# A change to a kernel

A Trainium2 kernel in raw Bass. Each change is traced through the code before it is run; then its result is given, and at the end why.

## The inputs

From the reference program:

~~~python
kernel_name = 'mk_conv_seq_d4_conv_nchw512_24daa1'
~~~

The reference program's inputs, by name, type and shape:

~~~text
x: float32 [2, 512, 32, 32]
L0_conv_bn1_g: float32 [512]
L0_conv_bn1_b: float32 [512]
L0_conv_bn2_g: float32 [512]
L0_conv_bn2_b: float32 [512]
L0_conv_qw: float32 [8, 64, 64]
L0_conv_kw: float32 [8, 64, 64]
L0_conv_vw: float32 [8, 64, 64]
L0_conv_out_w: float32 [512, 512]
L0_conv_out_b: float32 [512]
L0_conv_off_dw_w: float32 [64, 1, 6, 6]
L0_conv_off_dw_b: float32 [64]
L0_conv_off_pw_w: float32 [2, 64]
L0_conv_cpb_w1: float32 [2, 128]
L0_conv_cpb_b1: float32 [128]
L0_conv_cpb_w2: float32 [128, 128]
L0_conv_cpb_b2: float32 [128]
L0_conv_cpb_w3: float32 [128, 1]
L0_conv_cpb_b3: float32 [1]
L0_conv_mlp_w1: float32 [2048, 512]
L0_conv_mlp_b1: float32 [2048]
L0_conv_mlp_w2: float32 [512, 2048]
L0_conv_mlp_b2: float32 [512]
L1_conv_dw_w: float32 [256, 1, 3, 3]
L1_conv_dw_b: float32 [256]
L1_conv_pw_w: float32 [512, 256, 1, 1]
L1_conv_pw_b: float32 [512]
L1_conv_off_w: float32 [18, 512, 3, 3]
L1_conv_off_b: float32 [18]
L1_conv_dc_w: float32 [512, 512, 3, 3]
L1_conv_dc_b: float32 [512]
L1_conv_ln_g: float32 [512]
L1_conv_ln_b: float32 [512]
L1_conv_a_dw_w: float32 [256, 1, 3, 3]
L1_conv_a_dw_b: float32 [256]
L1_conv_a_pw_w: float32 [512, 256, 1, 1]
L1_conv_a_pw_b: float32 [512]
L2_conv_wq: float32 [64, 512]
L2_conv_bq: float32 [64]
L2_conv_wk: float32 [64, 512]
L2_conv_bk: float32 [64]
L2_conv_wv: float32 [512, 512]
L2_conv_bv: float32 [512]
L2_conv_gamma: float32 [1]
L3_conv_gn_scale: float32 [512]
L3_conv_gn_bias: float32 [512]
L3_conv_W_qkv: float32 [512, 1536]
L3_conv_b_qkv: float32 [1536]
L3_conv_W_out: float32 [512, 512]
L3_conv_b_out: float32 [512]
~~~

## The kernel

This version passes the check below. Parts that the changes do not touch are left out, as marked.

~~~python
from contextlib import ExitStack
import itertools
import math
import numpy as np
import concourse.bass as bass
from concourse import mybir
F32 = mybir.dt.float32
F32R = mybir.dt.float32r
BF16 = mybir.dt.bfloat16
I32 = mybir.dt.int32
U32 = mybir.dt.uint32
ALU = mybir.AluOpType
ACT = mybir.ActivationFunctionType
AX = mybir.AxisListType
P = 128
B, C, H, W = 2, 512, 32, 32
HW = H * W
TOK = B * HW
CT = C // P
NF = 512
NT = TOK // NF
GROUPS, DH = 8, 64
PAIRS = CT * B
NJ = 64
KPI = 16
HID = 4 * C
class Scope:
    used, held = [], ExitStack()
    def __init__(self, nc, stack, tag):
        self.nc, self.stack, self.tag = nc, stack, tag
    def sb(self, name, shape, dt=F32, side=None):
        return self.stack.enter_context(self.nc.sbuf_tensor(f"{self.tag}_{name}", shape, dt, side=side))
    def ps(self, name, shape):
        return self.stack.enter_context(self.nc.psum_tensor(f"{self.tag}_{name}", shape, F32))
    def sem(self, name):
        sem = Scope.held.enter_context(self.nc.semaphore(f"{self.tag}_{name}"))
        Scope.used.append(sem)
        return sem
# ... lines 39 to 44 left out
def layer0_sampling(nc, d, g):
    with ExitStack() as stack:
        s = Scope(nc, stack, "smp")
        Q, KBD, VBD, POS, PX, W1P = g["Q"], g["KBD"], g["VBD"], g["POS"], g["POSX"], g["W1P"]
        vec, ident = g["vec"], g["ident"]
        V = g["V"]
# ... lines 51 to 54 left out
        PR = H + 4
        QP = s.sb("qpad", [P, PAIRS * PR + 4, 4, W // 4 + 1])
        s1 = s.sb("s1", [P, CT])
        OFF = s.sb("off", [P, PAIRS * 9, 8])
# ... lines 59 to 64 left out
        KV = OFF[:].rearrange("p a x -> p (a x)")[:, 0:PAIRS * NJ].rearrange("p (a j) -> p a j", j=NJ)
# ... lines 66 to 71 left out
        pq = s.ps("pq", [P, 4, NF])
        pt = s.ps("pt", [P, 2, 4, P])
        pk = s.ps("pk", [P, PAIRS, NJ])
        po = s.ps("po", [P, NF])
        x_in = [s.sem(f"x_in{t}") for t in range(CT)]
        small_in, qw_in, w_in = s.sem("small_in"), s.sem("qw_in"), s.sem("w_in")
# ... lines 78 to 80 left out
        q_mm, q_ready, qp_ready = s.sem("q_mm"), s.sem("q_ready"), s.sem("qp_ready")
# ... lines 82 to 85 left out
        xt_mm, xt_ready = s.sem("xt_mm"), s.sem("xt_ready")
        kv_mm, kv_ready, k_mm, kbd_ready, v_mm, vbd_ready = (s.sem("kv_mm"), s.sem("kv_ready"), s.sem("k_mm"),
# ... lines 88 to 103 left out
        def _(sp):
# ... lines 105 to 111 left out
            for gh in range(2):
                rows = slice(gh * DH, gh * DH + DH)
# ... lines 114 to 118 left out
            for gh in range(2):
                rows = slice(gh * DH, gh * DH + DH)
# ... lines 121 to 134 left out
        def _(pool):
# ... lines 136 to 140 left out
            last = H + 1 + (PAIRS - 1) * PR
            rows = QP[:].rearrange("p h f i -> p h (f i)")
# ... lines 143 to 207 left out
        def _(act):
# ... lines 209 to 216 left out
            act.activation(OFG.rearrange("p (a j) -> p a j", j=NJ),
                           OFF[:].rearrange("p (a y) x -> p a (y x)", y=9)[:, :, 0:NJ], ACT.Gelu,
                           bias=V("off_dw_b")).then_inc(gelu_done, 1)
# ... lines 220 to 246 left out
        def _(v):
# ... lines 248 to 254 left out
            def queries(t):
                for n in range(NT):
                    b, half = divmod(n, 2)
                    row = (t * B + b) * PR + 1 + half * (NF // W)
                    v.wait_ge(q_ready, t * NT + n + 1)
                    columns = Q[:, t, n * NF:(n + 1) * NF].rearrange("p (h i f) -> p h f i", f=4, i=W // 4)
                    v.tensor_copy(QP[:, row:row + NF // W, 1:4, 0:W // 4], columns[:, :, 0:3, :]).then_inc(qp_ready, 1)
                    v.tensor_copy(QP[:, row:row + NF // W, 0, 1:W // 4 + 1], columns[:, :, 3, :]).then_inc(qp_ready, 1)
# ... lines 263 to 388 left out
def layer0_bias(nc, d, g):
    with ExitStack() as stack:
        s = Scope(nc, stack, "cpb")
        POS, POSX, W1P, V = g["POS"], g["POSX"], g["W1P"], g["V"]
# ... lines 393 to 398 left out
        RING = 8
# ... lines 400 to 408 left out
        w_in, split, win_zero, win_ready = s.sem("w_in"), s.sem("split"), s.sem("win_zero"), s.sem("win_ready")
# ... lines 410 to 437 left out
        def spread(eng, group, half):
            rows = NF // W
# ... lines 440 to 502 left out
        def _(pe):
            def layer1(quad):
                half, j, _ = quad_of(quad)
                for r in range(4):
                    rows = slice(32 * r, 32 * r + 32)
# ... lines 508 to 632 left out
def layer0_attention(nc, d, g):
    with ExitStack() as stack:
        s = Scope(nc, stack, "att")
        Q, KBD, VBD, AO, ident = g["Q"], g["KBD"], g["VBD"], g["AO"], g["ident"]
        NC = HW // P
# ... lines 638 to 640 left out
        AT = s.sb("at", [P, 2, HW])
        MX, SU = s.sb("mx", [P, 2, NC * 2]), s.sb("su", [P, 2, NC * 2])
        ps = s.ps("ps", [P, 2, NC, P])
        pa = s.ps("pa", [P, NC, P])
# ... lines 645 to 648 left out
        at_mm, at_ready, pv_mm, out_ready = s.sem("at_mm"), s.sem("at_ready"), s.sem("pv_mm"), s.sem("out_ready")
# ... lines 650 to 725 left out
        def _(act):
# ... lines 727 to 729 left out
            def outputs(a):
                for n in range(2):
                    act.wait_ge(pv_mm, 2 * a + n + 1)
                    act.copy(af[:, a * HW + n * NF:a * HW + (n + 1) * NF], pv[:, n, :]).then_inc(out_ready, 1)
# ... lines 734 to 746 left out
def layer0_mlp(nc, d, g):
    with ExitStack() as stack:
        s = Scope(nc, stack, "mlp")
        X, AO, WO, W1, W2, V = g["X"], g["AO"], g["WO"], g["W1"], g["W2"], g["V"]
        HT = HID // P
        RING = 6
# ... lines 753 to 759 left out
        ZERO = s.sb("zero", [P, C // 2])
        blank, borders = s.sem("blank"), s.sem("borders")
        py = s.ps("py", [P, CT, NF])
# ... lines 763 to 781 left out
        def _(sp):
            sp.wait_ge(blank, 1)
            HP = H + 4
# ... lines 785 to 796 left out
        def _(pe):
# ... lines 798 to 816 left out
            def first(n, m):
# ... lines 818 to 945 left out
def layer1(nc, d, g):
    with ExitStack() as stack:
        s = Scope(nc, stack, "dc")
        X, GATE, V, ident, WX = g["X"], g["GATE"], g["V"], g["ident"], g["X_AS_WEIGHTS"]
        HP = H + 4
        TAPS, K2 = 9, 2
        CHUNKS = HW // P
        S = NT * TAPS * 4
        SLOTS, GR, YR = 3, 5, 4
# ... lines 955 to 959 left out
        DH = s.sb("dh", [P, CT, TOK], F32R)
# ... lines 961 to 970 left out
        ONE, LJ = s.sb("one", [P, P], F32R), s.sb("lj", [P, C])
# ... lines 972 to 974 left out
        RS = s.sb("rs", [P, CT, B])
        OF = s.sb("of", [P, NF])
        OT = s.sb("ot", [P, NT, 18, 4])
        A = {n: s.sb(n, [P, S]) for n in ("py", "px", "fy", "fx", "gy", "gx")}
# ... lines 979 to 984 left out
        LM, LR, LN = (s.sb("lm", [P, NT, 4, 2]), s.sb("lr", [P, NT, 4]), s.sb("ln", [P, NT, 4]))
        py = s.ps("py4", [P, CT, NF])
        pn = s.ps("pn", [P, CT, NF])
# ... lines 988 to 994 left out
        in_a, w_in, grid_in, dcb_in = s.sem("in_a"), s.sem("w_in"), s.sem("grid_in"), s.sem("dcb_in")
# ... lines 996 to 1003 left out
        at, pooled, pool_dw, gate_mm, ga_ready, gsum, gate = (s.sem("at"), s.sem("pooled"), s.sem("pool_dw"),
# ... lines 1005 to 1011 left out
        part, sampled = s.sem("part"), s.sem("sampled")
        l_mean, l_var, l_std, l_rstd, l_shift, normed = (s.sem("l_mean"), s.sem("l_var"), s.sem("l_std"), s.sem("l_rstd"),
                                                         s.sem("l_shift"), s.sem("normed"))
        n_mm, sig, d_whole, gated, x_back, x_ready = (s.sem("n_mm"), s.sem("sig"), s.sem("d_whole"), s.sem("gated"),
                                                      [s.sem(f"x_back{n}") for n in range(NT)], s.sem("x_ready"))
# ... lines 1017 to 1022 left out
        def _(sp):
# ... lines 1024 to 1038 left out
            for i, (tap, b) in enumerate(ORDER):
                if tap >= SLOTS:
                    sp.wait_ge(sampled, (PLACE[tap - SLOTS, b] + 1) * CHUNKS)
                pixels = table[tap % SLOTS][b].rearrange("(y x) c -> y x c", x=HP)
# ... lines 1043 to 1092 left out
        def _(pe):
# ... lines 1094 to 1096 left out
            for half in range(2):
                for tap in range(TAPS):
                    ky, kx = divmod(tap, 3)
# ... lines 1100 to 1117 left out
            for k in range(CT):
                for tap in range(TAPS):
                    ky, kx = divmod(tap, 3)
# ... lines 1121 to 1138 left out
            for i, (tap, b) in enumerate(ORDER):
                pe.wait_ge(wh_ready, tap + 1)
                pe.wait_ge(wl_ready, tap + 1)
                for c in range(CHUNKS):
                    j = i * CHUNKS + c
                    pixels = slice(b * HW + c * P, b * HW + (c + 1) * P)
# ... lines 1145 to 1170 left out
        def _(act):
# ... lines 1172 to 1227 left out
            def deviations(n):
                act.activation(LR[:, n, :], LM[:, n, :, 1], ACT.Sqrt, scale=1.0 / C, bias=V("eps5")).then_inc(l_std, 1)
                act.wait_ge(l_shift, n + 1)
                for q in range(4):
                    act.activation(ACC[:, n * 4 + q, :], ACC[:, n * 4 + q, :], ACT.Identity, scale=LR[:, n, q:q + 1],
                                   bias=LN[:, n, q:q + 1]).then_inc(normed, 1)
# ... lines 1234 to 1263 left out
        def _(v):
            v.wait_ge(edged, 2)
            for i, (b, t) in enumerate(HALVES[:-1]):
                v.wait_ge(xp_ready, i + 1)
                o = DW[:, t, b * HW:(b + 1) * HW].rearrange("p (h w) -> p h w", h=H)
                for tap in range(TAPS):
                    ky, kx = divmod(tap, 3)
# ... lines 1271 to 1322 left out
            v.wait_ge(at, n)
            for a, name in enumerate("yx"):
                v.tensor_copy(A["f" + name][:], IY[:, a, :]).then_inc(at, 1)
            n += 2
            v.wait_ge(at, n)
            for name in "yx":
                v.tensor_tensor(A["g" + name][:], A["f" + name][:], A["p" + name][:], ALU.is_gt).then_inc(at, 1)
            n += 2
            v.wait_ge(at, n)
            for name in "yx":
                v.tensor_tensor(A["f" + name][:], A["f" + name][:], A["g" + name][:], ALU.subtract).then_inc(at, 1)
            n += 2
            v.wait_ge(at, n)
            for name in "yx":
                v.tensor_tensor(A["p" + name][:], A["p" + name][:], A["f" + name][:], ALU.subtract).then_inc(at, 1)
            v.scalar_tensor_tensor(A["fy"][:], A["fy"][:], float(HP), A["fx"][:], ALU.mult, ALU.add).then_inc(at, 1)
            n += 3
            v.wait_ge(at, n)
            v.tensor_tensor(A["fy"][:], A["fy"][:], GRID[:, 2, :], ALU.add).then_inc(at, 1)
            for name in "yx":
                v.tensor_scalar(A["g" + name][:], A["p" + name][:], -1.0, 1.0, ALU.mult, ALU.add).then_inc(at, 1)
            n += 3
            v.wait_ge(at, n)
            v.tensor_copy(IDX[:, 0, :], A["fy"][:]).then_inc(at, 1)
            v.tensor_scalar(IDX[:, 1, :], A["fy"][:], float(HP), None, ALU.add).then_inc(at, 1)
            n += 2
            v.wait_ge(at, n)
            v.sem_inc(idx_ready, 1)
            for k, (ny, nx) in enumerate((("gy", "gx"), ("gy", "px"), ("py", "gx"), ("py", "px"))):
                v.tensor_tensor(WT[:, k, :], A[ny][:], A[nx][:], ALU.mult).then_inc(at, 1)
            n += 4
            v.wait_ge(at, n)
# ... lines 1355 to 1361 left out
            def sample(u, tap, b, c):
# ... lines 1363 to 1366 left out
                for k in range(4):
                    if k:
                        v.wait_ge(part, u * 3 + k)
                    v.scalar_tensor_tensor(o, G[:, u % GR, k // 2, (k % 2) * C:(k % 2 + 1) * C], WT[:, k, col:col + 1],
                                           DCB[:] if tap == 0 and k == 0 else o, ALU.mult, ALU.add
                                           ).then_inc(part if k < 3 else sampled, 1)
            def shifts(n):
                v.wait_ge(l_std, n + 1)
                v.reciprocal(LR[:, n, :], LR[:, n, :]).then_inc(l_rstd, 1)
# ... lines 1376 to 1381 left out
            def output(n, m):
                cols = slice(n * NF, (n + 1) * NF)
                if m == 0:
                    v.wait_ge(x_back[n], 16)
                    v.wait_ge(gate, 1)
                v.wait_ge(gated, n * CT + m + 1)
                v.scalar_tensor_tensor(X[:, m, cols], OUT[:, m, :], GATE[:, m, n // 2:n // 2 + 1], X[:, m, cols],
                                       ALU.add, ALU.mult).then_inc(x_ready, 1)
            for i, (tap, b) in enumerate(ORDER):
                for c in range(CHUNKS):
# ... lines 1392 to 1398 left out
                    if i == len(ORDER) - 2:
                        (gated_part if c % 2 == 0 else output)(0, c // 2)
                    elif i == len(ORDER) - 1:
                        if c < CT:
                            gated_part(1, c)
                        if 0 < c <= CT:
                            output(1, c - 1)
            for m in range(CT):
                gated_part(2, m)
            for m in range(CT):
                output(2, m)
            shifts(3)
            for m in range(CT):
                gated_part(3, m)
            for m in range(CT):
                output(3, m)
def layer2(nc, d, g):
    with ExitStack() as stack:
        s = Scope(nc, stack, "lin")
# ... lines 1418 to 1485 stand in the diff
                    if i >= 2:
                        pe.wait_ge(xt_a if i % 2 == 0 else xt_v, i // 2)
                    for k in range(CT):
# ... lines 1489 to 1632 stand in the diff
        X, V = g["X"], g["V"]
        qk_parts, v_heads = g["qk_parts"], g["v_heads"]
        NC, HEADS, RING = HW // P, C // DH, 4
        BV, AVG = g["B_V"], g["GROUP_AVG"]
        HH, HL = s.sb("hh", [P, CT, TOK], F32R), s.sb("hl", [P, CT, TOK], F32R)
        WQH, WQL, WVH, WVL = g["W_PARTS"]
        FULL = s.sb("full", [P, CT, NF])
        ST = s.sb("st", [P, CT, NT, 6])
        MV, GM = s.sb("mv", [P, CT, B, 2]), s.sb("gm", [P, CT, B, 2])
        DV, RS, SH = s.sb("dv", [P, CT, B]), s.sb("rs", [P, CT, B]), s.sb("sh", [P, CT, B])
        R1, R2 = s.sb("r1", [P, RING, NF], F32R), s.sb("r2", [P, RING, NF], F32R)
        VE = s.sb("ve", [P, RING, C])
        pg = s.ps("pg", [P, 2, NF])
        pq = s.ps("pq", [P, RING, NF])
        pv = s.ps("pv", [P, 2, C])
        stats, mv_ready, avg_mm, step = (s.sem(n) for n in ("stats", "mv_ready", "avg_mm", "step"))
        std, full, hh_ready, hl_ready, qk_mm, r1_ready, r2_ready = (s.sem(n) for n in ("std", "full", "hh_ready", "hl_ready", "qk_mm", "r1_ready", "r2_ready"))
# ... lines 1650 to 1656 left out
        def _(sp):
            sp.dma_start(g["x_dram"], X[:].rearrange("p t n -> p (t n)")).then_inc(x_out, 16)
# ... lines 1659 to 1678 left out
        def _(pe):
# ... lines 1680 to 1699 left out
            with pe.Fori(0, NT) as n:
                col = bass.ds(n * NF, NF)
                for m in range(2 * CT):
# ... lines 1703 to 1707 left out
                    mm.then_inc(qk_mm, 1)
        @block.scalar
        def _(act):
            act.wait_ge(step, 4)
            act.activation(RS[:], DV[:], ACT.Sqrt, bias=V("eps6")).then_inc(std, 1)
            act.wait_ge(step, 8)
            for i in range(NT * CT):
# ... lines 1715 to 1717 left out
                act.activation(FULL[:, m, :], X[:, m, n * NF:(n + 1) * NF], ACT.Identity,
                               bias=SH[:, m, n // 2:n // 2 + 1], scale=RS[:, m, n // 2:n // 2 + 1]).then_inc(full, 1)
            with act.Fori(0, NT) as n:
                for m in range(2 * CT):
                    act.wait_ge(qk_mm, n * 2 * CT + m + 1)
                    act.wait_ge(part_out[m % RING], n * 32 * PER + 32 * (m // RING) + 16)
                    act.activation(R1[:, m % RING, :], pq[:, m % RING, :], ACT.Identity, bias=V("b_qk", m)).then_inc(r1_ready, 1)
# ... lines 1725 to 1774 left out
def layer3_attention(nc, d, g):
    with ExitStack() as stack:
        s = Scope(nc, stack, "sa")
        AO, ident = g["AO"], g["ident"]
        qk_parts, v_heads = g["qk_parts"], g["v_heads"]
        af = AO[:].rearrange("p t n -> p (t n)")
        NC = HW // P
        STEPS = 2 * NC
        UNITS = 2 * NC
        SLOTS = 3
# ... lines 1785 to 1794 left out
        MM = s.sb("mm", [P, 2, UNITS], F32R)
        MT = s.sb("mt", [2 * UNITS, 2, P], F32R)
        RC = s.sb("rc", [P, NF])
        ONE, ZERO = s.sb("one", [P, DH]), s.sb("zero", [2, HW])
        MXP = s.sb("mxp", [P, UNITS, 2])
        pa, pb = s.ps("pa", [P, 2, NF]), s.ps("pb", [P, 2, NF])
# ... lines 1801 to 1815 left out
        PIECES = 4
# ... lines 1817 to 1894 left out
        def _(pe):
            def first_pass(pair, n):
                u, c = divmod(n, NC)
                j, cols, out = pair % SLOTS, slice(c * P, (c + 1) * P), bank(pair, n)
                for half in range(2):
                    if maxima_taken(pair, n, half):
                        pe.wait_ge(max_done, maxima_taken(pair, n, half))
                    keys = slice(half * NF, (half + 1) * NF)
# ... lines 1903 to 1910 left out
            def second_pass(pair, u, c):
                half, k = divmod(c, NC)
                j, keys, cols = pair % SLOTS, slice(k * P, (k + 1) * P), slice(half * NF, (half + 1) * NF)
# ... lines 1914 to 1990 left out
        def _(v):
            def unit_max(pair, n):
# ... lines 1993 to 1996 left out
                else:
                    for half in range(2):
                        v.wait_ge(a_mm, (pair * UNITS + n) * 2 + half + 1)
                        v.tensor_reduce(MXP[:, n, half:half + 1], pa[:, half, :], AX.X, ALU.max).then_inc(max_done, 1)
            def maxima(pair):
# ... lines 2002 to 2010 left out
                v.tensor_tensor(MM[:, 1, :], MX[:], MM[:, 0, :].bitcast(F32), ALU.subtract).then_inc(m_step, 1)
            def invert(pair, half, piece):
# ... lines 2013 to 2018 left out
                v.reciprocal(RC[:, cols], psm[:, cols]).then_inc(rec_done, 1)
            def scale(pair, half):
                h = pair * 2 + half
                at = pair * HW + half * NF
                v.wait_ge(rec_done, (h + 1) * PIECES)
                v.wait_ge(pv_mm, h + 1)
                v.tensor_tensor(af[:, at:at + NF], po[:, half, :], RC[:], ALU.mult).then_inc(out_ready, 1)
# ... lines 2026 to 2045 left out
def layer3_project(nc, d, g, out):
    with ExitStack() as stack:
        s = Scope(nc, stack, "op")
        X, AO, V = g["X"], g["AO"], g["V"]
        WO = g["W_OUT"]
        py = s.ps("py", [P, 2 * CT, NF])
        y_mm, x_ready, stored = s.sem("y_mm"), s.sem("x_ready"), s.sem("stored")
# ... lines 2053 to 2056 left out
        def _(sp):
            sp.dma_start(X[:].rearrange("p t n -> p (t n)"), g["x_dram"]).then_inc(x_in, 16)
            for n in range(NT):
                b, half = divmod(n, 2)
                for m in range(CT):
                    sp.wait_ge(x_ready, n * CT + m + 1)
                    sp.dma_start(out.rearrange("b (t p) h w -> t p b (h w)", p=P)[m, :, b, half * NF:(half + 1) * NF],
                                 X[:, m, n * NF:(n + 1) * NF]).then_inc(stored, 16)
            sp.wait_ge(stored, 16 * NT * CT)
        @block.tensor
        def _(pe):
            for n in range(NT):
                for m in range(CT):
                    i = n * CT + m
                    if i >= BANKS:
                        pe.wait_ge(x_ready, i - BANKS + 1)
# ... lines 2073 to 2075 left out
                    mm.then_inc(y_mm, 1)
        @block.vector
        def _(v):
            v.wait_ge(x_in, 16)
            for n in range(NT):
                for m in range(CT):
                    i = n * CT + m
                    o = X[:, m, n * NF:(n + 1) * NF]
                    v.wait_ge(y_mm, i + 1)
                    v.scalar_tensor_tensor(o, py[:, i % BANKS, :], V("b_out", m), o, ALU.add, ALU.add).then_inc(x_ready, 1)
class Columns:
    def __init__(self):
        self.at, self.n, self.tile = {}, 0, None
    def add(self, name, width):
        self.at[name] = self.n
        self.n += width
    def __call__(self, name, col=0, n=1):
        return self.tile[:, self.at[name] + col:self.at[name] + col + n]
# ... lines 2094 to 2100 stand in the diff
                 ("eps5", 1), ("eps6", 1)]
def columns():
    c = Columns()
    for name, width in WEIGHT_COLUMNS + SHAPE_COLUMNS:
        c.add(name, width)
    return c
def shape_columns():
    f = np.float32
    p = np.arange(P)
    group, half, axis, term = p // 32, (p // 16) % 2, (p // 8) % 2, p % 8
    key = 8 * half + 4 * (term == 6) + group
    u_of = np.array([0, 1, 2, 0, 1, 0, 9, 9])
    w_of = np.array([0, 0, 0, 1, 1, 2, 0, 1])
    up, wp = u_of[term], w_of[term]
    one = ((term >= 6) & ~((axis == 1) & (term == 7))).astype(f)
    wp = np.where((axis == 1) & (term == 6), 2, wp)
    cols = [(-(p % W)).astype(f)[:, None],
            np.stack([-(4 * c + p // W) for c in range(8)], 1).astype(f),
            np.stack([wp == k for k in range(3)], 1).astype(f),
# ... lines 2120 to 2126 left out
            np.full((P, 1), 1e-5, f), np.full((P, 1), 1e-6, f)]
    return np.concatenate(cols, axis=1).astype(f)
def sample_grid():
    n, tap, q = (a.reshape(1, -1) for a in np.meshgrid(np.arange(NT), np.arange(9), np.arange(4), indexing="ij"))
    p = np.arange(P)[:, None]
    return np.stack([(n % 2) * (NF // W) + q * (P // W) + p // W + tap // 3 - 1, p % W + tap % 3 - 1 + 0 * n,
                     2 * (W + 4) + 2 + 0 * n + 0 * p], axis=1).astype(np.float32)
def lay_out(inputs):
    i = {k.replace("_conv", ""): np.asarray(v) for k, v in inputs.items()}
    col = lambda a: a.reshape(-1, P).T
    both = lambda a: np.concatenate([a, a], axis=0)
    taps = lambda a: a.reshape(-1, P, 9).transpose(1, 0, 2).reshape(P, -1)
    qkv = lambda a: a.reshape(-1, C // DH, 3, DH).transpose(0, 2, 1, 3).reshape(-1, 3 * C).squeeze()
    every = lambda a: np.broadcast_to(a.reshape(1, -1), (P, a.size))
    w = {"bn1_g": col(i["L0_bn1_g"]), "bn1_b": col(i["L0_bn1_b"]), "bn2_g": col(i["L0_bn2_g"]), "bn2_b": col(i["L0_bn2_b"]),
         "out_b": col(i["L0_out_b"]), "mlp_b1": col(i["L0_mlp_b1"]), "mlp_b2": col(i["L0_mlp_b2"]),
         "off_dw_b": both(i["L0_off_dw_b"].reshape(64, 1)), "off_dw_w": both(i["L0_off_dw_w"].reshape(64, 36)),
         "off_pw_w": both(i["L0_off_pw_w"].T), "cpb_b2": i["L0_cpb_b2"].reshape(P, 1), "cpb_w3": i["L0_cpb_w3"].reshape(P, 1),
         "cpb_b3": every(i["L0_cpb_b3"]), "cpb_w1": i["L0_cpb_w1"].T, "cpb_b1": i["L0_cpb_b1"].reshape(P, 1),
# ... lines 2146 to 2152 stand in the diff
    w1 = i["L0_cpb_w1"]
    w1rows = np.concatenate([np.concatenate([w1[a][None]] * 6 + [i["L0_cpb_b1"][None]] * 2) for _ in range(8) for a in (0, 1)])
    return {"x": i["x"], "vec": vec, "ident": np.eye(P, dtype=np.float32), "sample_grid": sample_grid(),
            "qwT": i["L0_qw"].transpose(0, 2, 1), "kwT": i["L0_kw"].transpose(0, 2, 1), "vwT": i["L0_vw"].transpose(0, 2, 1),
            "w1rows": w1rows, "cpb_w2": i["L0_cpb_w2"],
            "pw_wT": i["L1_pw_w"][:, :, 0, 0].T, "a_pw_wT": i["L1_a_pw_w"][:, :, 0, 0].T,
# ... lines 2159 to 2166 stand in the diff
            "out_wT": i["L0_out_w"].T, "mlp_w1T": i["L0_mlp_w1"].T, "mlp_w2T": i["L0_mlp_w2"].T}
def build(nc, d, out):
    next_lot()
    with ExitStack() as stack:
        s = Scope(nc, stack, "net")
        g = {"V": columns()}
        g["vec"] = g["V"].tile = s.sb("vec", [P, g["V"].n])
        g["ident"] = s.sb("ident", [P, P])
        with ExitStack() as room:
            g["X_AS_WEIGHTS"] = Scope(nc, room, "net").sb("conv_w", [P, 2, 2, CT, C], F32R)
        g["X"] = s.sb("x", [P, CT, TOK])
        with ExitStack() as l0:
            a = Scope(nc, l0, "l0")
            SPARE = 16
            g["bias_dram"] = nc.dram_tensor("bias_dram", (SPARE + GROUPS * B * NJ, HW), F32).ap()
            g["bias"] = g["bias_dram"][SPARE:, :]
            g["Q"] = a.sb("q", [P, CT, TOK])
            attention = ExitStack()
# ... lines 2185 to 2216 left out
        with ExitStack() as l3:
# ... lines 2218 to 2228 left out
            weights_in = g["weights_in"] = a.sem("weights_in")
            def prefetch_layer3(sp):
                for tile, src in ((g["GROUP_AVG"], d["group_avg"]), (g["B_V"], d["b_v_rows"]),
                                  (g["W_V"], d["w_vT"].rearrange("(k p) o -> p k o", p=P)),
                                  (g["W_QK"], d["w_qkT"].rearrange("(k p) o -> p k o", p=P))):
                    sp.dma_start(tile[:], src).then_inc(weights_in, 16)
            g["prefetch"], g["prefetch_done"] = prefetch_layer3, lambda sp: sp.wait_ge(weights_in, 64)
# ... lines 2236 to 2261 left out
~~~

## The check

Each version is built for the chip and then run in the instruction-level simulator with its race detector on. The run must end, and the outputs must be finite and agree with the reference within bounds. A version can fail by a data race, a semaphore race, a deadlock, NaN or inf, wrong values, a read of memory that it has not written, or a refusal by the build. The simulator fills memory that was never written with NaN and refuses most reads of bytes that still belong to an earlier tile.

## Change 1, to the kernel above

~~~diff
--- before.py
+++ after.py
@@ -1418,68 +1418,56 @@
         X, V, ident = g["X"], g["V"], g["ident"]
         D, NC = DH, HW // P
         PARAM = 10.0
-        WQ, WK = s.sb("wq", [P, CT, D]), s.sb("wk", [P, CT, D])
-        WV = s.sb("wv", [P, CT, C])
-        BK, BV = s.sb("bk", [P, D]), s.sb("bv", [D, C])
-        KT = s.sb("kt", [P, B, NC, D])
-        KM, KR = s.sb("km", [P, B, NC, D]), s.sb("kr", [P, B, NC, D])
-        QT = s.sb("qt", [D, NT, NF])
-        QM, QR = s.sb("qm", [D, NT, NF]), s.sb("qr", [D, NT, NF])
+        WQK = s.sb("wqk", [P, CT, 2, P])
+        WV, BV = s.sb("wv", [P, CT, C]), s.sb("bv", [P, C])
+        HI, LO, F = s.sb("hi", [P, NT, NF]), s.sb("lo", [P, NT, NF]), s.sb("f", [P, NT, NF])
         XT = s.sb("xt", [P, B, NC, C])
-        KX = s.sb("kx", [D, B, C])
-        KXT = s.sb("kxt", [P, B, CT, D])
-        KV = s.sb("kv", [D, B, C])
-        KS = s.sb("ks", [D, B])
-        KSB = s.sb("ksb", [D, B, D])
-        RN = s.sb("rn", [D, NT, NF])
-        QN = QM
+        KR = s.sb("kr", [P, NC, 2, D])
+        KX, KXT, KV = s.sb("kx", [P, C]), s.sb("kxt", [P, CT, P]), s.sb("kv", [P, B, C])
+        KS, KSB = s.sb("ks", [P, B]), s.sb("ksb", [P, B, D])
+        RN, QN = s.sb("rn", [P, NF]), s.sb("qn", [P, B, NF])
         ONE = s.sb("one", [P, 1])
-        pq, pk = s.ps("pq", [D, NF]), s.ps("pk", [P, NC, D])
-        px, pa = s.ps("px", [P, 2, C]), s.ps("pa", [P, 2, NF])
-        pkx, pks = s.ps("pkx", [D, C]), s.ps("pks", [D, NF])
+        pq, px = s.ps("pq", [P, 2, NF]), s.ps("px", [P, 2, C])
+        pk, pkx = s.ps("pk", [P, NC, D]), s.ps("pkx", [P, C])
+        pks, pn = s.ps("pks", [P, NF]), s.ps("pn", [P, NF])
+        pa = pq
         weights_in = g["weights_in"]
-        w_in, one, q_mm, q_raw, k_mm, k_raw = (s.sem("w_in"), s.sem("one"), s.sem("q_mm"), s.sem("q_raw"),
-                                               s.sem("k_mm"), s.sem("k_raw"))
-        q_low, q_high, q_exp, q_ready = s.sem("q_low"), s.sem("q_high"), s.sem("q_exp"), s.sem("q_ready")
-        k_low, k_high, k_exp, k_ready = s.sem("k_low"), s.sem("k_high"), s.sem("k_exp"), s.sem("k_ready")
+        wqk_in, w_in, one = s.sem("wqk_in"), s.sem("w_in"), s.sem("one")
+        qk_mm, lo_min, hi_ready, lo_exp, f_ready = (s.sem(n) for n in ("qk_mm", "lo_min", "hi_ready", "lo_exp", "f_ready"))
         xt_mm, xt_a, xt_v = s.sem("xt_mm"), s.sem("xt_a"), s.sem("xt_v")
-        kx_mm, kx_ready, ks_ready, kxt_mm, kxt_ready, kv_mm, kv_ready, ksb_ready = (
-            s.sem(n) for n in ("kx_mm", "kx_ready", "ks_ready", "kxt_mm", "kxt_ready", "kv_mm", "kv_ready", "ksb_ready"))
+        k_mm, kr_a, kr_v, kx_mm, kx_ready, ks_ready, ksb_ready, kxt_mm, kxt_ready, kv_mm, kv_ready = (
+            s.sem(n) for n in ("k_mm", "kr_a", "kr_v", "kx_mm", "kx_ready", "ks_ready", "ksb_ready", "kxt_mm", "kxt_ready",
+                               "kv_mm", "kv_ready"))
         n_mm, rn_ready, qn_ready, at_mm, x_ready = (s.sem(n) for n in ("n_mm", "rn_ready", "qn_ready", "at_mm", "x_ready"))
-        norms = [pq[:], pk[0:D].rearrange("p c d -> p (c d)")]
         split_h, split_l = s.sem("split_h"), s.sem("split_l")
         block = s.block()
         PIECES = ([(g["W_V"][:, k, :], g["W_PARTS"][2][:, k, :], g["W_PARTS"][3][:, k, :]) for k in range(CT)] +
                   [(g["W_QK"][:, k, c:c + NF], g["W_PARTS"][0][:, k, c:c + NF], g["W_PARTS"][1][:, k, c:c + NF])
                    for k in range(CT) for c in (0, NF)])
+        def of_queries(n):
+            return slice(0, D) if n % 2 == 0 else slice(D, P)
+        def of_keys(n):
+            return slice(D, P) if n % 2 == 0 else slice(0, D)
         @block.sync
         def _(sp):
-            sp.dma_start(WQ[:], d["wqT"].rearrange("(k p) o -> p k o", p=P)).then_inc(w_in, 16)
-            sp.dma_start(WK[:], d["wkT"].rearrange("(k p) o -> p k o", p=P)).then_inc(w_in, 16)
+            sp.dma_start(WQK[:], d["wqkT"].rearrange("(k p) a o -> p k a o", p=P)).then_inc(wqk_in, 16)
             sp.dma_start(WV[:], d["wvT"].rearrange("(k p) o -> p k o", p=P)).then_inc(w_in, 16)
-            sp.dma_start(BK[:], d["bk_rows"]).then_inc(w_in, 16)
             sp.dma_start(BV[:], d["bv_rows"]).then_inc(w_in, 16)
             g["prefetch"](sp)
             for sem in g["spent"]:
                 sp.sem_clear(sem)
-            sp.wait_ge(w_in, 80)
+            sp.wait_ge(wqk_in, 16)
+            sp.wait_ge(w_in, 32)
             g["prefetch_done"](sp)
         @block.tensor
         def _(pe):
-            def queries(n):
-                if n:
-                    pe.wait_ge(q_raw, n)
+            def queries_keys(n):
+                if n >= 2:
+                    pe.wait_ge(hi_ready, n - 1)
                 for k in range(CT):
-                    mm = pe.matmul(pq[:], WQ[:, k, :], X[:, k, n * NF:(n + 1) * NF], start=(k == 0), stop=(k == CT - 1))
-                mm.then_inc(q_mm, 1)
-            def keys(b):
-                if b:
-                    pe.wait_ge(k_raw, b)
-                for c in range(NC):
-                    at = b * HW + c * P
-                    for k in range(CT):
-                        mm = pe.matmul(pk[:, c, :], X[:, k, at:at + P], WK[:, k, :], start=(k == 0), stop=(k == CT - 1))
-                mm.then_inc(k_mm, 1)
+                    mm = pe.matmul(pq[:, n % 2, :], WQK[:, k, n % 2, :], X[:, k, n * NF:(n + 1) * NF],
+                                   start=(k == 0), stop=(k == CT - 1))
+                mm.then_inc(qk_mm, 1)
             def pixels(b):
                 for c in range(NC):
                     i = b * NC + c
@@ -1489,144 +1477,196 @@
                         mm = pe.transpose(px[:, i % 2, k * P:(k + 1) * P], X[:, k, b * HW + c * P:b * HW + (c + 1) * P],
                                           ident[:])
                     mm.then_inc(xt_mm, 1)
+            def keys(b):
+                if b:
+                    pe.wait_ge(kr_a, b)
+                for n in range(2 * b, 2 * b + 2):
+                    pe.wait_ge(f_ready, n + 1)
+                    rows = of_keys(n)
+                    for c in range(NC // 2):
+                        mm = pe.transpose(pk[:, n % 2 * NC // 2 + c, :], F[rows, n, c * P:(c + 1) * P], ident[rows, rows])
+                mm.then_inc(k_mm, 1)
             def key_products(b):
-                pe.wait_ge(k_ready, b + 1)
+                pe.wait_ge(kr_v, b + 1)
                 pe.wait_ge(xt_a, (b + 1) * NC // 2)
                 pe.wait_ge(xt_v, (b + 1) * NC // 2)
                 if b:
                     pe.wait_ge(kv_ready, b)
                     pe.wait_ge(ks_ready, b)
                 for c in range(NC):
-                    pe.matmul(pkx[:], KR[:, b, c, :], XT[:, b, c, :], start=(c == 0), stop=(c == NC - 1))
+                    pe.matmul(pks[:, 0:1], KR[:, c].rearrange("p a d -> p (a d)"), ONE[:], start=(c == 0), stop=(c == NC - 1))
                 for c in range(NC):
-                    mm = pe.matmul(pks[:, 0:1], KR[:, b, c, :], ONE[:], start=(c == 0), stop=(c == NC - 1))
+                    mm = pe.matmul(pkx[:], KR[:, c].rearrange("p a d -> p (a d)"), XT[:, b, c, :],
+                                   start=(c == 0), stop=(c == NC - 1))
                 mm.then_inc(kx_mm, 1)
             def key_values(b):
                 pe.wait_ge(kx_ready, b + 1)
+                if b:
+                    pe.wait_ge(kxt_ready, b)
+                else:
+                    pe.wait_ge(xt_a, B * NC // 2)
                 for k in range(CT):
-                    mm = pe.transpose(px[:, 0, k * D:(k + 1) * D], KX[:, b, k * P:(k + 1) * P], ident[0:D, 0:D])
+                    mm = pe.transpose(px[:, 0, k * P:(k + 1) * P], KX[:, k * P:(k + 1) * P], ident[:])
                 mm.then_inc(kxt_mm, 1)
                 pe.wait_ge(kxt_ready, b + 1)
                 for k in range(CT):
-                    mm = pe.matmul(pkx[:], KXT[:, b, k, :], WV[:, k, :], start=(k == 0), stop=(k == CT - 1))
+                    mm = pe.matmul(pkx[:], KXT[:, k, :], WV[:, k, :], start=(k == 0), stop=(k == CT - 1))
                 mm.then_inc(kv_mm, 1)
-            def outputs(b):
+            def norms(b):
                 pe.wait_ge(ksb_ready, b + 1)
+                if b:
+                    pe.wait_ge(rn_ready, b)
                 for n in range(2 * b, 2 * b + 2):
-                    pe.wait_ge(q_ready, n + 1)
-                    if n >= 2:
-                        pe.wait_ge(rn_ready, n - 1)
-                    pe.matmul(norms[n % 2], KSB[:, b, :], QR[:, n, :], start=True, stop=True).then_inc(n_mm, 1)
+                    rows = of_queries(n)
+                    mm = pe.matmul(pn[rows, :], KSB[rows, b, :], F[rows, n, :], start=True, stop=True)
+                mm.then_inc(n_mm, 1)
+            def outputs(b, first, last):
                 pe.wait_ge(kv_ready, b + 1)
-                for n in range(2 * b, 2 * b + 2):
+                for i in range(b * 2 * CT + first, b * 2 * CT + last):
+                    n, m = divmod(i, CT)
+                    rows = of_queries(n)
                     pe.wait_ge(qn_ready, n + 1)
-                    for m in range(CT):
-                        i = n * CT + m
-                        if i >= 2:
-                            pe.wait_ge(x_ready, i - 1)
-                        pe.matmul(pa[:, i % 2, :], KV[:, b, m * P:(m + 1) * P], QN[:, n, :], start=True, stop=True
-                                  ).then_inc(at_mm, 1)
-            pe.wait_ge(w_in, 80)
+                    if i >= 2:
+                        pe.wait_ge(x_ready, i - 1)
+                    pe.matmul(pa[:, i % 2, :], KV[rows, b, m * P:(m + 1) * P], QN[rows, b, :], start=True, stop=True
+                              ).then_inc(at_mm, 1)
+            pe.wait_ge(wqk_in, 16)
+            queries_keys(0)
+            queries_keys(1)
+            pixels(0)
+            queries_keys(2)
+            keys(0)
+            queries_keys(3)
             pe.wait_ge(one, 1)
-            for b in range(B):
-                keys(b)
-                queries(2 * b)
-                pixels(b)
-                queries(2 * b + 1)
-                if b:
-                    pe.wait_ge(q_raw, 2 * b + 2)
-                    outputs(b - 1)
-                key_products(b)
-                key_values(b)
-            outputs(B - 1)
+            key_products(0)
+            pixels(1)
+            pe.wait_ge(w_in, 32)
+            key_values(0)
+            norms(0)
+            keys(1)
+            key_products(1)
+            outputs(0, 0, 2)
+            norms(1)
+            key_values(1)
+            outputs(0, 2, 2 * CT)
+            outputs(1, 0, 2 * CT)
         @block.gpsimd
         def _(pool):
             pool.memset(ONE[:], 1.0).then_inc(one, 1)
-            for n in range(NT):
-                pool.wait_ge(q_raw, n + 1)
-                pool.tensor_scalar(QR[:, n, :], QT[:, n, :], 0.0, PARAM, ALU.max, ALU.mult).then_inc(q_high, 1)
-                if n == 1:
-                    for i, (whole, high, low) in enumerate(PIECES):
-                        pool.wait_ge(split_h, i + 1)
-                        pool.tensor_tensor(low, whole, high.bitcast(F32), ALU.subtract).then_inc(split_l, 1)
+            for i, (whole, high, low) in enumerate(PIECES):
+                pool.wait_ge(split_h, i + 1)
+                pool.tensor_tensor(low, whole, high.bitcast(F32), ALU.subtract).then_inc(split_l, 1)
         @block.scalar
         def _(act):
+            def high(n):
+                act.wait_ge(lo_min, n + 1)
+                act.activation(HI[:, n, :], pq[:, n % 2, :], ACT.Relu, bias=V("bqk", n % 2)).then_inc(hi_ready, 1)
+            def exponential(n):
+                act.activation(LO[:, n, :], LO[:, n, :], ACT.Exp, scale=PARAM).then_inc(lo_exp, 1)
+            def pixels(b, c):
+                act.wait_ge(xt_mm, b * NC + c + 1)
+                act.copy(XT[:, b, c, :], px[:, 0, :]).then_inc(xt_a, 1)
             def keys(b):
-                act.wait_ge(k_low, b + 1)
-                act.activation(KM[:, b], KM[:, b], ACT.Exp, scale=PARAM).then_inc(k_exp, 1)
-            def query_bias(n):
-                act.wait_ge(q_mm, n + 1)
-                act.activation(QT[:, n, :], pq[:], ACT.Identity, bias=V("bq")[0:D, :]).then_inc(q_raw, 1)
-            def query_exp(n):
-                act.wait_ge(q_low, n + 1)
-                act.activation(QM[:, n, :], QM[:, n, :], ACT.Exp, scale=PARAM).then_inc(q_exp, 1)
-            act.wait_ge(w_in, 80)
-            for b in range(B):
-                keys(b)
-                query_bias(2 * b)
-                for c in range(0, NC, 2):
-                    i = b * NC + c
-                    act.wait_ge(xt_mm, i + 1)
-                    act.copy(XT[:, b, c, :], px[:, 0, :]).then_inc(xt_a, 1)
-                query_bias(2 * b + 1)
+                act.wait_ge(k_mm, b + 1)
+                if b:
+                    act.wait_ge(kx_mm, b)
+                act.copy(KR[:, :, 0, :], pk[:]).then_inc(kr_a, 1)
+            def key_products(b):
                 act.wait_ge(kx_mm, b + 1)
-                act.copy(KX[:, b, :], pkx[:]).then_inc(kx_ready, 1)
+                if b:
+                    act.wait_ge(kxt_mm, b)
+                act.copy(KX[:], pkx[:]).then_inc(kx_ready, 1)
                 act.wait_ge(kxt_mm, b + 1)
-                act.copy(KXT[:, b], px[:, 0, 0:CT * D].rearrange("p (k o) -> p k o", k=CT)).then_inc(kxt_ready, 1)
-                query_exp(2 * b)
-                query_exp(2 * b + 1)
-                if b == 0:
-                    act.wait_ge(weights_in, 64)
-                    for whole, high, low in PIECES:
-                        act.copy(high, whole).then_inc(split_h, 1)
+                if b:
+                    act.wait_ge(kv_mm, b)
+                act.copy(KXT[:], px[:, 0, :].rearrange("p (k o) -> p k o", k=CT)).then_inc(kxt_ready, 1)
+            high(0)
+            exponential(0)
+            high(1)
+            pixels(0, 0)
+            exponential(1)
+            for c in range(2, NC, 2):
+                pixels(0, c)
+            high(2)
+            keys(0)
+            exponential(2)
+            high(3)
+            exponential(3)
+            act.wait_ge(weights_in, 64)
+            for i, (whole, part, _) in enumerate(PIECES):
+                act.copy(part, whole).then_inc(split_h, 1)
+            for c in range(0, NC, 2):
+                pixels(1, c)
+            key_products(0)
+            keys(1)
+            key_products(1)
         @block.vector
         def _(v):
-            def outputs(b):
-                for n in range(2 * b, 2 * b + 2):
-                    v.wait_ge(n_mm, n + 1)
-                    v.reciprocal(RN[:, n, :], norms[n % 2]).then_inc(rn_ready, 1)
-                    v.wait_ge(rn_ready, n + 1)
-                    v.wait_ge(q_ready, n + 1)
-                    v.tensor_tensor(QN[:, n, :], QR[:, n, :], RN[:, n, :], ALU.mult).then_inc(qn_ready, 1)
-                for n in range(2 * b, 2 * b + 2):
-                    for m in range(CT):
-                        o = X[:, m, n * NF:(n + 1) * NF]
-                        v.wait_ge(at_mm, n * CT + m + 1)
-                        v.scalar_tensor_tensor(o, pa[:, (n * CT + m) % 2, :], V("gamma"), o, ALU.mult, ALU.add
-                                               ).then_inc(x_ready, 1)
-            v.wait_ge(w_in, 80)
-            for b in range(B):
-                v.wait_ge(k_mm, b + 1)
-                v.tensor_tensor(KT[:, b], pk[:], BK[:].unsqueeze(1).broadcast_to([P, NC, D]), ALU.add).then_inc(k_raw, 1)
-                v.wait_ge(k_raw, b + 1)
-                v.tensor_scalar(KM[:, b], KT[:, b], 0.0, None, ALU.min).then_inc(k_low, 1)
-                v.tensor_scalar(KR[:, b], KT[:, b], 0.0, PARAM, ALU.max, ALU.mult).then_inc(k_high, 1)
-                for c in range(1, NC, 2):
-                    i = b * NC + c
-                    v.wait_ge(xt_mm, i + 1)
-                    if b and c == 1:
-                        v.wait_ge(kxt_ready, b)
-                    v.tensor_copy(XT[:, b, c, :], px[:, 1, :]).then_inc(xt_v, 1)
-                    if c == 3:
-                        v.wait_ge(k_high, b + 1)
-                        v.wait_ge(k_exp, b + 1)
-                        v.tensor_tensor(KR[:, b], KR[:, b], KM[:, b], ALU.add).then_inc(k_ready, 1)
-                for n in range(2 * b, 2 * b + 2):
-                    v.wait_ge(q_raw, n + 1)
-                    v.tensor_scalar(QM[:, n, :], QT[:, n, :], 0.0, None, ALU.min).then_inc(q_low, 1)
-                if b:
-                    outputs(b - 1)
+            def low(n):
+                v.wait_ge(qk_mm, n + 1)
+                v.tensor_scalar(LO[:, n, :], pq[:, n % 2, :], V("bqk", n % 2), 0.0, ALU.add, ALU.min).then_inc(lo_min, 1)
+            def feature(n):
+                v.wait_ge(hi_ready, n + 1)
+                v.wait_ge(lo_exp, n + 1)
+                v.scalar_tensor_tensor(F[:, n, :], HI[:, n, :], PARAM, LO[:, n, :], ALU.mult, ALU.add).then_inc(f_ready, 1)
+            def pixels(b, c):
+                v.wait_ge(xt_mm, b * NC + c + 1)
+                v.tensor_copy(XT[:, b, c, :], px[:, 1, :]).then_inc(xt_v, 1)
+            def keys(b):
+                v.wait_ge(kr_a, b + 1)
+                v.tensor_copy(KR[:, :, 1, :], KR[:, :, 0, :]).then_inc(kr_v, 1)
+            def key_sums(b):
                 v.wait_ge(kx_mm, b + 1)
                 v.tensor_copy(KS[:, b:b + 1], pks[:, 0:1]).then_inc(ks_ready, 1)
                 v.wait_ge(ks_ready, b + 1)
-                v.tensor_scalar(KSB[:, b, :], KS[:, b:b + 1].broadcast_to([D, D]), 1e-10, None, ALU.add).then_inc(ksb_ready, 1)
+                v.tensor_scalar(KSB[:, b, :], KS[:, b:b + 1].broadcast_to([P, D]), 1e-10, None, ALU.add).then_inc(ksb_ready, 1)
+            def key_values(b):
                 v.wait_ge(kv_mm, b + 1)
                 v.scalar_tensor_tensor(KV[:, b, :], BV[:], KS[:, b:b + 1], pkx[:], ALU.mult, ALU.add).then_inc(kv_ready, 1)
-                for n in range(2 * b, 2 * b + 2):
-                    v.wait_ge(q_high, n + 1)
-                    v.wait_ge(q_exp, n + 1)
-                    v.tensor_tensor(QR[:, n, :], QR[:, n, :], QM[:, n, :], ALU.add).then_inc(q_ready, 1)
-            outputs(B - 1)
+            def inverse(b):
+                v.wait_ge(n_mm, b + 1)
+                if b:
+                    v.wait_ge(qn_ready, 2 * b)
+                v.reciprocal(RN[:], pn[:]).then_inc(rn_ready, 1)
+            def scaled(n):
+                rows = of_queries(n)
+                v.wait_ge(rn_ready, n // 2 + 1)
+                v.tensor_tensor(QN[rows, n // 2, :], F[rows, n, :], RN[rows, :], ALU.mult).then_inc(qn_ready, 1)
+            def output(i):
+                n, m = divmod(i, CT)
+                o = X[:, m, n * NF:(n + 1) * NF]
+                v.wait_ge(at_mm, i + 1)
+                v.scalar_tensor_tensor(o, pa[:, i % 2, :], V("gamma"), o, ALU.mult, ALU.add).then_inc(x_ready, 1)
+            low(0)
+            low(1)
+            feature(0)
+            pixels(0, 1)
+            feature(1)
+            for c in range(3, NC, 2):
+                pixels(0, c)
+            low(2)
+            keys(0)
+            feature(2)
+            low(3)
+            feature(3)
+            key_sums(0)
+            for c in range(1, NC, 2):
+                pixels(1, c)
+            v.wait_ge(w_in, 32)
+            key_values(0)
+            inverse(0)
+            keys(1)
+            scaled(0)
+            scaled(1)
+            key_sums(1)
+            output(0)
+            output(1)
+            inverse(1)
+            scaled(2)
+            scaled(3)
+            key_values(1)
+            for i in range(2, NT * CT):
+                output(i)
 def layer3_front(nc, d, g):
     with ExitStack() as stack:
         s = Scope(nc, stack, "gn")
@@ -2094,7 +2134,7 @@
 WEIGHT_COLUMNS = [("bn1_g", 4), ("bn1_b", 4), ("bn2_g", 4), ("bn2_b", 4), ("out_b", 4), ("mlp_b1", 16), ("mlp_b2", 4),
                   ("off_dw_b", 1), ("off_dw_w", 36), ("off_pw_w", 2), ("cpb_b2", 1), ("cpb_w3", 1), ("cpb_b3", 1), ("cpb_w1", 2), ("cpb_b1", 1),
                   ("pw_b", 4), ("off_b", 1), ("dw_w", 18), ("dw_b", 2), ("a_dw_w", 18), ("a_dw_b", 2), ("a_pw_b", 4),
-                  ("dc_b", 4), ("ln_g", 4), ("ln_b", 4), ("bq", 1), ("gamma", 1),
+                  ("dc_b", 4), ("ln_g", 4), ("ln_b", 4), ("bqk", 2), ("gamma", 1),
                   ("gn_scale", 4), ("gn_bias", 4), ("b_qk", 8), ("b_out", 4)]
 SHAPE_COLUMNS = [("neg_px", 1), ("neg_py", 8), ("w_part", 3), ("u_part", 3), ("u_one", 1), ("j_mask", KPI), ("half_mask", 2), ("axis_mask", 2),
                  ("grid_q", 32), ("j_grid", 128),
@@ -2146,7 +2186,7 @@
          "off_b": np.concatenate([np.pad(i["L1_off_b"], (0, 14)).reshape(32, 1)] * 4),
          "gn_scale": col(i["L3_gn_scale"]), "gn_bias": col(i["L3_gn_bias"]), "b_out": col(i["L3_b_out"]),
          "b_qk": col(qkv(i["L3_b_qkv"])[:2 * C]),
-         "bq": both(i["L2_bq"].reshape(64, 1)), "gamma": every(i["L2_gamma"]),
+         "bqk": np.stack([np.concatenate([i["L2_bq"], i["L2_bk"]]), np.concatenate([i["L2_bk"], i["L2_bq"]])], axis=1), "gamma": every(i["L2_gamma"]),
          **{n: taps(i["L1_" + n]) for n in ("dw_w", "a_dw_w")},
          **{n: col(i["L1_" + n]) for n in ("pw_b", "dw_b", "a_dw_b", "a_pw_b", "dc_b", "ln_g", "ln_b")}}
     vec = np.concatenate([w[n] for n, _ in WEIGHT_COLUMNS] + [shape_columns()], axis=1)
@@ -2159,8 +2199,8 @@
             "off_wT": i["L1_off_w"].transpose(2, 3, 1, 0).reshape(9, C, 18),
             "dc_b_rows": every(i["L1_dc_b"]),
             "dc_wT": i["L1_dc_w"].transpose(2, 3, 1, 0).reshape(9, C, C),
-            "wqT": i["L2_wq"].T, "wkT": i["L2_wk"].T, "wvT": i["L2_wv"].T,
-            "bk_rows": every(i["L2_bk"]), "bv_rows": every(i["L2_bv"])[0:DH],
+            "wqkT": np.stack([np.concatenate([i["L2_wq"], i["L2_wk"]]).T, np.concatenate([i["L2_wk"], i["L2_wq"]]).T], axis=1),
+            "wvT": i["L2_wv"].T, "bv_rows": every(i["L2_bv"]),
             "w_qkT": qkv(i["L3_W_qkv"])[:, :2 * C], "w_vT": qkv(i["L3_W_qkv"])[:, 2 * C:], "w_out": i["L3_W_out"],
             "b_v_rows": every(qkv(i["L3_b_qkv"])[2 * C:]),
             "group_avg": np.kron(np.eye(8, dtype=np.float32), np.full((16, 16), 1 / 16, np.float32)),
~~~

### Trace

1. Hunks in order.
 - Buffers: WQ/WK/BK/KT/KM/QT/QM/QR go. WQK, HI, LO, F, single-slot KX/KXT/KR, 128-row KV/KS/KSB/BV, RN and QN come.
 - PSUM: `pq` [P,2,NF], `px`, `pk`, `pkx`, `pks`, `pn`, with `pa = pq`.
 - Semaphores: q_*/k_* other than `k_mm` give way to wqk_in, qk_mm, lo_min, hi_ready, lo_exp, f_ready, kr_a, kr_v.
 - Sync: three input DMAs, waits 16 and 32.
 - Tensor: fused queries_keys, key transposes, doubled key products, norms, split outputs.
 - Gpsimd: only ONE and the PIECES subtraction.
 - Scalar and vector: new op orders.
 - Host: `bqk` has width 2; `wqkT` and a 128-row `bv_rows` are added.

2. Space. PSUM banks are pq 2, px 2, pk 8*64*4 = 2048 B so 1, pkx 1, pks 1, pn 1. The total is 8 of 8. SBUF old tiles come to about 101132 B per partition. New tiles: 4096+8192+2048+24576+32768+4096+2048+2048+4096+8+512+2048+4096+4 = 90636 B. That is smaller even with one more vec column. Layer semaphores fall from 32 to 29.

3. Host layout. `np.concatenate([wq, wk]).T` is (512,128), and stacking on axis 1 gives (512,2,128), matching `"(k p) a o -> p k a o"` onto [128,4,2,128]. Slot 0 gives queries on rows 0-63 and keys on 64-127; slot 1 is swapped. `bqk` stacks the biases in the same order, (128,2) against width 2. `of_queries`/`of_keys` follow n%2 and agree with this.

4. Are the inputs landed before use? `pe.wait_ge(wqk_in, 16)` covers its one DMA. w_in gets 16+16, and both readers, tensor before key_values(0) and vector before reading BV, wait for the full 32. The removed 80-waits on scalar guarded nothing it now reads: weights reach it behind `act.wait_ge(weights_in, 64)`. ONE is guarded by `pe.wait_ge(one, 1)`.

5. Can vector and scalar read a pq bank together? `low(n)` waits qk_mm n+1, and `high(n)` waits lo_min n+1, so the two reads of one bank are ordered. queries_keys(2) rewrites bank 0 after hi_ready 1, and queries_keys(3) rewrites bank 1 after hi_ready 2; each implies the matching low finished. low(1) against high(0) touches banks 1 and 0.

6. Feature value: HI = relu(x+b), LO = exp(10*min(x+b,0)), F = 10*HI+LO, the old formula. exponential(n) follows high(n), whose wait on lo_min n+1 proves LO[n] written. feature(n) waits both hi_ready and lo_exp.

7. keys(b). For n=2b, rows 64:128 go to chunks 0..3; for n=2b+1, rows 0:64 go to chunks `1*8//2 + c` = 4..7. The [64,128] input with `ident[rows, rows]` gives [128,64]. The chunk order equals XT's. Does the row-tile change in one pk bank matter? The Trainium skill's PSUM page says writes from different row tiles into one bank and quadrant may collide. Here the fourth even transpose (tile row 64) and the first odd one (tile row 0) have only `pe.wait_ge(f_ready, n + 1)` between them. That wait may already be true and does not prove the earlier transpose finished. Their columns are disjoint and nothing accumulates, so the values in program order are right. The same page and the tensor engine page have matmuls starting and completing in program order, but that does not exclude overlap. This stays an open chip risk; nothing printed shows that the simulator's check orders two writes of one queue otherwise.

8. KR reuse. Scalar keys(0) copies pk after k_mm 1 and vector duplicates it after kr_a 1. For b=1 the scalar copy waits k_mm 2 and kx_mm 1, so the products reading KR are over. The tensor transposes for b=1 wait kr_a 1 before rewriting pk.

9. key_products. `KR[:, c]` flattened is [128,128], so pkx and pks carry the key rows twice, which puts the same KV and KS on both halves. At b=1, kv_ready 1 and ks_ready 1 free pkx and pks; scalar's earlier pkx read was ordered by kx_ready 1. XT counts: xt_a and xt_v need 4, then 8, and each engine supplies four per b.

10. key_values. Does px bank 0 still hold pixels? For b=0 tensor waits xt_a 8, the last even copy (i=14). For b=1 it waits kxt_ready 1. Scalar rewrites KX after kxt_mm 1 and KXT after kv_mm 1. The KXT matmul overwrites pkx after kxt_ready, which scalar signals only after its pkx copy. KV = BV*KS+pkx, as before.

11. n even writes pn[0:64], n odd pn[64:128], from the same row range, so the quadrants differ. Is one n_mm increment enough? Matmuls complete in program order, by the Trainium skill's tensor engine page. F[2], F[3] were awaited by keys(1) before norms(1). pn is rewritten after rn_ready 1; RN is rewritten after qn_ready 2.

12. scaled(n) reads F written by the same vector engine. n_mm comes from tensor, which had waited f_ready 2 (b=0) or 4 (b=1), so the read is ordered transitively. Both SBUF inputs start in the same quadrant.

13. pa aliases pq. The first output matmul needs qn_ready 1, signalled after vector passed feature(3), which waited hi_ready 4; all pq reads are done. i=0,1 need no x_ready. i=2 needs 1, i=4 needs 3, i=15 needs 14, so each bank's previous reader has finished and row tiles never overlap in one bank. The ranges are 0..1, 2..7, 8..15. output(0) overwrites X after every tensor read of X, since those precede at_mm 1 in the queue.

14. Deadlock walk.
 - Tensor pixels(0) needs scalar pixels after high(1), which needs low(1); available.
 - Scalar keys(0) needs f_ready 2; vector gives feature(1) after pixels(0,1).
 - Vector keys(0) needs kr_a 1, then low(3) needs qk_mm 4, which needs hi_ready 2.
 - key_sums(0) needs kx_mm 1, issued before pixels(1).
 - Vector keys(1) needs kr_a 2; scalar needs k_mm 2; tensor needs ksb_ready 1, done earlier.
 - key_sums(1) needs kx_mm 2, which precedes outputs(0,0,2).
 - inverse(1) needs n_mm 2, with ksb_ready 2 already given. key_values(1) needs kx_ready 2, and scalar needs no vector op there.
 - Vector then consumes outputs 2..15 while tensor waits x_ready; no cycle.

15. PIECES. Gpsimd waits split_h i+1 per piece; scalar increments 12 times after weights_in 64. Gpsimd touches no PSUM.

16. Weighing. No missing wait, wrong index or unwritten read turned up. The riskiest new access is the pk bank shared across two row tiles in step 7, where only queue order and disjoint columns stand. The riskiest reuse, `pa = pq`, is closed by `pe.wait_ge(qn_ready, n + 1)` behind feature(3). The forecast is that the version passes, with a bank conflict in pk as the leading alternative.

Verdict before the run: it passes the check (chance of passing: 84 in 100).

### Result

The version failed with a data race.

~~~text
PsumBankConflict: PSUM bank conflict (core 0): PE WRITE(lin_pk) and the earlier PE WRITE(lin_pk) both use PSUM bank 4, partitions 0-31, and nothing orders them: the earlier instruction is PE instruction #13490 and engine PE is only synchronized with PE instructions through #13474. PSUM collision: two Tensor Engine matmuls from different row tiles (stationary operands at SBUF partitions 64 and 0, tiling mode 64x128) write the same PSUM bank quadrant (partitions 0-127 and 0-127) without ordering. The PE array runs different row tiles of one tiling mode concurrently; on trn2 this is NRT error 1004 (PSUM_COLLISION) at 4 or more fp32 columns per matmul and silently wrong sums at 1-2 columns.
Prior Instruction I-12671 :  PE Matmult out=[dt.float32@lin_pk_set+192:[[512, 128], [1, 64]]] in=[dt.float32@net_ident_set+8256:[[128, 64], [1, 64]], dt.float32@lin_f_set+131456:[[2048, 64], [1, 128]]] start_tensor_calc=True stop_tensor_calc=True is_transpose=True tile_size=(64, 128) tile_position=(64, 0) 
Current Instruction I-12673 :  PE Matmult wait:S[lin_f_ready]>=2 out=[dt.float32@lin_pk_set+256:[[512, 128], [1, 64]]] in=[dt.float32@net_ident_set:[[128, 64], [1, 64]], dt.float32@lin_f_set+512:[[2048, 64], [1, 128]]] start_tensor_calc=True stop_tensor_calc=True is_transpose=True tile_size=(64, 128) tile_position=(0, 0) 
~~~

## Trying a fix

Step 7 found it. The write to `lin_pk_set+192` is chunk 3 from row tile 64; the one to `+256`, behind `lin_f_ready` >= 2, is chunk 4 from row tile 0. The second half must wait for the first half's completion, which `k_mm` can count.

~~~diff
--- before.py
+++ after.py
@@ -1482,9 +1482,11 @@
                     pe.wait_ge(kr_a, b)
                 for n in range(2 * b, 2 * b + 2):
+                    if n:
+                        pe.wait_ge(k_mm, n)
                     pe.wait_ge(f_ready, n + 1)
                     rows = of_keys(n)
                     for c in range(NC // 2):
                         mm = pe.transpose(pk[:, n % 2 * NC // 2 + c, :], F[rows, n, c * P:(c + 1) * P], ident[rows, rows])
-                mm.then_inc(k_mm, 1)
+                    mm.then_inc(k_mm, 1)
             def key_products(b):
                 pe.wait_ge(kr_v, b + 1)
@@ -1568,5 +1570,5 @@
                 act.copy(XT[:, b, c, :], px[:, 0, :]).then_inc(xt_a, 1)
             def keys(b):
-                act.wait_ge(k_mm, b + 1)
+                act.wait_ge(k_mm, 2 * b + 2)
                 if b:
                     act.wait_ge(kx_mm, b)
~~~

`k_mm` now rises once per four transposes, to 4 in all. Each half waits for the one before it, and scalar waits for 2 and 4, so its copy still follows both halves. No semaphore or space is added, and no wait depends on later work. `pa` reuse is ordered by `x_ready`. The remaining risk is a later fault hidden by this one, chiefly `norms`, whose two row tiles share bank `pn` in different quadrants under one increment. Chance of passing: 85 in 100.

The patched version passed the check.

The run confirms that the completion wait cures the fault; the patched version was not run on a chip. It gives up the overlap of the two halves' transposes in `pk`. For n=2 the new wait adds nothing, because `kr_a` 1 already follows `k_mm` 2. `norms` also passed, its two row tiles writing different quadrants of `pn`. That pass does not settle `norms` on a chip: the vendor's rule quoted on the Trainium skill's PSUM page keeps different row tiles off one bank at the same time, while the error measured there was for one bank and quadrant. No wait separates the two `norms` matmuls of one `b`.

## Why change 1 failed

By the Trainium skill's PSUM page, different row tiles may not access one PSUM bank at the same time, and software must order them. Before the change, every key matmul contracted over all 128 partitions, and the norm matmuls that also wrote `pk`, through `norms[1]`, all contracted over partitions 0 to 63. No two row tiles of one tiling mode met in `pk`. A chip is at risk too: the page measured error 1004 at 4 or more fp32 columns, and each transpose here writes 64. This kernel on a chip: not run.

The trace in hindsight. Step 7 reached the exact pair and let it go. It set "Their columns are disjoint and nothing accumulates" against the hazard and called the rest "an open chip risk", because nothing printed showed how the check treats two writes of one queue. It also softened the page to "may collide", where the page leaves the ordering to software, reports error 1004 as measured, and says that guarding goes by bank and quadrant, not by address. With `rows` flipping between 64:128 and 0:64, a full 128-partition output in one bank and no completion wait at the seam, that was enough to forecast a bank conflict. Step 16 then said that no missing wait had turned up, which is false, since the wait between the two halves was missing, and ranked the fault as an alternative to a pass.

The counts in step 2 hold: 8 banks, 90636 bytes, 32 against 29 semaphores. Step 13 was right that `pa` is safe across row tiles, since `x_ready` orders reuse of each bank. Step 11 was right that the `pn` halves lie in different quadrants.

To carry over. When a change makes matmuls or transposes contract over partial partition ranges that alternate, check each pair from different row tiles of one tiling mode for a shared PSUM bank and quadrant, and require a wait or an explicit drain that proves the earlier write finished; queue order and disjoint columns do not count.
